# A change to a kernel

A Trainium2 kernel in raw Bass. Each change is traced through the code before it is run; then its result is given, and at the end why.

## The inputs

From the reference program:

~~~python
kernel_name = 'mk_xattn_ffn_d1_seqx_r4_b2c8f8'
~~~

The reference program's inputs, by name, type and shape:

~~~text
x: float32 [16, 128, 512]
ctx_1024: float32 [16, 128, 256]
fside_BxSx2_0: float32 [16, 128, 2]
L0_xattn_Wq: float32 [512, 512]
L0_xattn_Wkv: float32 [256, 1024]
L0_xattn_Wout: float32 [512, 512]
L0_xattn_bout: float32 [512]
L0_ffn_Wc: float32 [1024, 512]
L0_ffn_temperature: float32 []
L0_ffn_genes: float32 [1024, 64]
L0_ffn_Wd: float32 [512, 64]
L0_ffn_Wu: float32 [512, 64]
L0_ffn_norm_w: float32 [512]
L0_ffn_scale: float32 []
~~~

## The kernel

This version passes the check below. Parts that the changes do not touch are left out, as marked.

~~~python
from contextlib import ExitStack
import concourse.bass as bass
from concourse import mybir
P = 128
TILES = 16
DIM, CTX = 512, 256
HEADS, HD = 32, 16
GENES, GD = 1024, 64
TOP = 32
XK, CK, GK = DIM // P, CTX // P, GENES // P
XSLOTS = 6
GROUPS = 4
GH = HEADS // GROUPS
LN_EPS = 1e-5
RMS_EPS = 2.0 ** -23
UNIT = 2048.0
REMOVED = -3.0e38
ROPE_FREQS = [10000.0 ** (-j / 4) for j in range(4)]
TWO_PI_HI, TWO_PI_LO = 6.28125, 6.283185307179586 - 6.28125
f32, f32r = mybir.dt.float32, mybir.dt.float32r
f16, i32 = mybir.dt.float16, mybir.dt.int32
ALU = mybir.AluOpType
ACT = mybir.ActivationFunctionType
def build(nc, x, ctx, pos, wq, wkv, wout, bout, wc, temp, genes, wd, wu, norm_w, scale, out):
    stack = ExitStack()
    with stack:
        def sb(name, shape, dt=f32):
            return stack.enter_context(nc.sbuf_tensor(name, shape, dt))
        def ps(name):
            return stack.enter_context(nc.psum_tensor(name, [P, 1024], f32))
        def sem(name):
            return stack.enter_context(nc.semaphore(name))
        wq_h, wq_l = sb("wq_h", [P, XK, DIM], f32r), sb("wq_l", [P, XK, DIM], f32r)
        wkv_h, wkv_l = sb("wkv_h", [P, CK, 2 * DIM], f32r), sb("wkv_l", [P, CK, 2 * DIM], f32r)
        wout_h, wout_l = sb("wout_h", [P, XK, DIM], f32r), sb("wout_l", [P, XK, DIM], f32r)
        wcT_h, wcT_l = sb("wcT_h", [P, XK, GENES], f32r), sb("wcT_l", [P, XK, GENES], f32r)
        wduT_h, wduT_l = sb("wduT_h", [2 * GD, 2 * DIM], f32r), sb("wduT_l", [GD, 2 * DIM], f32r)
        genes_sb = sb("genes_sb", [P, GK, 2 * GD])
        du_raw = sb("du_raw", [P, 2, XK, 2 * GD])
        bout_sb = sb("bout_sb", [P, DIM])
        norm_sb = sb("norm_sb", [P, XK])
        wc_scale = sb("wc_scale", [P, XK])
        up_scale = sb("up_scale", [P, XK])
        knob = sb("knob", [P, 4])
        minus_half = sb("minus_half", [P, 1])
        ident = sb("ident", [P, P])
        ident16 = sb("ident16", [P, P], f16)
        pos_raw = sb("pos_raw", [TILES, 2 * P])
        cos_t, sin_t = sb("cos_t", [P, TILES * 8]), sb("sin_t", [P, TILES * 8])
        stage_a = sb("stage_a", [P, 4096])
        stage_b = sb("stage_b", [P, 6144])
        wc_raw = stage_a[:, :].rearrange("p (g d) -> p g d", d=DIM)
        wkv_raw = stage_b[:, 0:2048]
        wq_raw = stage_b[:, 2048:4096]
        wout_raw = stage_b[:, 4096:6144]
        probs = [stage_a[:, 0:1024], stage_a[:, 1024:2048]]
        gene_w = stage_a[:, 2048:3072]
        gene_wT = stage_a[:, 3072:4096]
        qk_sb = stage_b[:, 0:1024]
        qk_cos, qk_sin = stage_b[:, 1024:2048], stage_b[:, 2048:3072]
        logit = stage_b[:, 3072:4096]
        rest = stage_b[:, 4096:5120]
        oT_sb = stage_b[:, 5120:6144]
        x_ring = sb("x_ring", [P, XSLOTS * DIM])
        ctx_sb = sb("ctx_sb", [P, CTX])
        xn = sb("xn", [P, DIM])
        xT_h, xT_l = sb("xT_h", [P, DIM], f32r), sb("xT_l", [P, DIM], f32r)
        cT_h, cT_l = sb("cT_h", [P, CTX], f32r), sb("cT_l", [P, CTX], f32r)
        turned = sb("turned", [P, 2 * DIM])
        parts = sb("parts", [P, 2 * HEADS, 4, HD], f16)
        qT, kT = sb("qT", [P, HEADS // 2 * P], f16), sb("kT", [P, HEADS // 2 * P], f16)
        v_ext = sb("v_ext", [P, HEADS, 32])
        attn = sb("attn", [P, DIM])
        aT_h, aT_l = sb("aT_h", [P, DIM], f32r), sb("aT_l", [P, DIM], f32r)
        yn = sb("yn", [P, DIM])
        angle = attn[:, 0:3 * TILES * 8].rearrange("p (n a) -> p n a", n=3)
        turns = yn[:, 0:TILES * 8].bitcast(i32)
        yT_h, yT_l = sb("yT_h", [P, DIM], f32r), sb("yT_l", [P, DIM], f32r)
        down = sb("down", [P, DIM])
        row_max = sb("row_max", [P, HEADS])
        neg_max = sb("neg_max", [P, P], f16)
# ... lines 82 to 94 left out
        score_a, score_b, dense, gene = ps("score_a"), ps("score_b"), ps("dense"), ps("gene")
        s_wq, s_wkv, s_wout, s_wc, s_du, s_small, s_genes, s_pos = (sem(n) for n in (
            "wq_in", "wkv_in", "wout_in", "wc_in", "du_in", "small_in", "genes_in", "pos_in"))
        s_posT = sem("pos_in_psum")
        s_ident = sem("ident_ready")
        s_pool_setup = sem("pool_setup")
        s_setup = sem("dve_setup")
        s_wq_h, s_wkv_h, s_wout_h, s_duT_h = (sem(n) for n in ("wq_h_done", "wkv_h_done", "wout_h_done", "duT_h_done"))
        s_wcT = sem("wcT_in_psum")
        s_duT = sem("duT_in_psum")
        s_trig = sem("trig_ready")
        s_angle, s_scales, s_consts, s_up = (sem(n) for n in (
            "angles_ready", "scales_ready", "constants_ready", "up_weights_scaled"))
        s_split_kv, s_split_q, s_split_out = sem("wkv_split"), sem("wq_split"), sem("wout_split")
        s_split_wcT, s_split_duT = sem("wcT_split"), sem("duT_split")
        s_wcT_h = sem("wcT_h_done")
# ... lines 111 to 115 left out
        s_q, s_k, s_v = sem("q_in_psum"), sem("k_in_psum"), sem("v_in_psum")
        s_q_sb, s_k_sb, s_v_sb = sem("q_read"), sem("k_read"), sem("v_read")
# ... lines 118 to 149 left out
        def slot(t):
            if isinstance(t, int):
                return x_ring[:, (t % XSLOTS) * DIM:(t % XSLOTS + 1) * DIM]
            return x_ring[:, bass.ds((t % XSLOTS) * DIM, DIM)]
        def trig(table, t):
            at = table[:, t * 8:(t + 1) * 8] if isinstance(t, int) else table[:, bass.ds(t * 8, 8)]
            return at.unsqueeze(1).broadcast_to([P, 2 * HEADS, 8])
        q_parts, k_parts = parts[:, 0:HEADS], parts[:, HEADS:2 * HEADS]
        def head_major(t, n):
            return t[:, n * DIM:(n + 1) * DIM].rearrange("p (h d) -> p h d", d=HD)
        def pair_in(n, m):
            at = n * HEADS + 2 * m
            return parts[:, at:at + 2].rearrange("p h l d -> p (h l d)")
        def rows_of(t, head):
            r = 64 * (head % 2)
            return t[r:r + 64, (head // 2) * P:(head // 2 + 1) * P]
# ... lines 166 to 169 left out
        def last_tile(t):
            return isinstance(t, int) and t == TILES - 1
        def first(t):
            return isinstance(t, int) and t == 0
        def hold(eng):
            eng.wait_ge(s_trig, 1)
        def run(eng, begin, filling, iteration, draining):
            begin()
            for i in range(2, 5):
                filling(*(i - n if i >= n else None for n in range(5)))
            with eng.Fori(5, TILES) as i:
                iteration(i, i - 1, i - 2, i - 3, i - 4)
            for i in range(TILES, TILES + 4):
                draining(*(i - n if i - n < TILES else None for n in range(5)))
        @block.sync
        def _(sp):
            def load_x(t):
                if isinstance(t, int):
                    src = x[t]
                else:
                    src = x[bass.ds(t, 1)].rearrange("o p n -> p (o n)")
                sp.dma_start(slot(t), src).then_inc(s_x, 16)
            def load_ctx(t):
                if isinstance(t, int):
                    src = ctx[t]
                else:
                    src = ctx[bass.ds(t, 1)].rearrange("o p n -> p (o n)")
                sp.dma_start(ctx_sb[:], src).then_inc(s_ctx, 16)
# ... lines 198 to 206 left out
            load_ctx(0)
            sp.dma_start(wkv_raw, wkv.rearrange("(k p) n -> p k n", p=P)).then_inc(s_wkv, 16)
            sp.wait_ge(s_x, 16)
            load_x(1)
# ... lines 211 to 220 left out
            def next_x(t):
                loaded, stored = (t + 1) * 16, (t + 2 - XSLOTS) * 16
                sp.wait_ge(s_x, loaded)
                if not isinstance(t, int) or t >= XSLOTS:
                    sp.wait_ge(s_out, stored)
                load_x(t + 1)
            def next_ctx(t):
                sp.wait_ge(s_cT, t + 1)
                load_ctx(t + 1)
            def shift(t):
                sp.wait_ge(s_nmT_sb, t + 1)
                for n, row in enumerate((48, 49, 112, 113)):
                    sp.dma_start(qT[row:row + 1, :],
                                 neg_maxT[n * 16:(n + 1) * 16, :]).then_inc(s_shift, 16)
            def iteration(l, a, b, c, d):
                if l is not None and not (isinstance(l, int) and (l == 0 or l == TILES - 1)):
                    next_x(l)
                if a is not None and not (isinstance(a, int) and a == TILES - 1):
                    next_ctx(a)
                if b is not None:
                    shift(b)
                if d is not None:
                    store(d)
# ... lines 244 to 251 left out
        def _(pool):
# ... lines 253 to 257 left out
            pool.wait_ge(s_pool_setup, 2)
            def ln1(t):
                pool.wait_ge(s_var1, t + 1)
                pool.tensor_tensor(rstd1[:], var1[:], minus_half[:], ALU.pow).then_inc(s_rstd1, 1)
            def add_bout(t):
                hold(pool)
                pool.wait_ge(s_xn, t + 1)
                pool.tensor_tensor(slot(t), slot(t), bout_sb[:], ALU.add).then_inc(s_xb, 1)
            def rope(t, n):
                def halves(m):
                    return m[:, n * DIM:(n + 1) * DIM].rearrange("p (a j) -> p a j", j=8)
                hold(pool)
                pool.wait_ge((s_q_sb, s_k_sb)[n], t + 1)
                if not first(t):
                    pool.wait_ge(s_rot[n], t)
                pool.tensor_tensor(halves(qk_cos), halves(qk_sb), trig(cos_t, t), ALU.mult).then_inc(s_cosm[n], 1)
                pool.tensor_tensor(halves(qk_sin), halves(qk_sb), trig(sin_t, t), ALU.mult).then_inc(s_sinm[n], 1)
            def rope_sum(t, n):
                c = qk_cos[:, n * DIM:(n + 1) * DIM].rearrange("p (two h j) -> p two h j", two=2, j=8)
                s = qk_sin[:, n * DIM:(n + 1) * DIM].rearrange("p (two h j) -> p two h j", two=2, j=8)
                o = turned[:, n * DIM:(n + 1) * DIM].rearrange("p (h two j) -> p h two j", two=2, j=8)
                pool.wait_ge(s_cosm[n], t + 1)
                pool.wait_ge(s_sinm[n], t + 1)
                if not first(t):
                    pool.wait_ge(s_hi[n], t)
                    pool.wait_ge(s_lo[n], t)
                pool.tensor_tensor(o[:, :, 0], c[:, 0], s[:, 1], ALU.subtract)
                pool.tensor_tensor(o[:, :, 1], c[:, 1], s[:, 0], ALU.add).then_inc(s_rot[n], 1)
            def split_lo(t, n):
                pool.wait_ge(s_rot[n], t + 1)
                pool.wait_ge(s_hi[n], t + 1)
                if not first(t):
                    pool.wait_ge(s_tr[2 * n + 1], t)
                to = (q_parts[:, :, 1], k_parts[:, :, 2])[n]
                pool.tensor_tensor(to, head_major(turned, n), (q_parts, k_parts)[n][:, :, 0],
                                   ALU.subtract).then_inc(s_lo[n], 1)
            def ln2(t):
                pool.wait_ge(s_var2, t + 1)
                if not first(t):
                    pool.wait_ge(s_normx, t)
                pool.tensor_tensor(rstd2[:], var2[:], minus_half[:], ALU.pow).then_inc(s_norm2, 1)
            def finish(t):
                hold(pool)
                pool.wait_ge(s_t2, t + 1)
                pool.tensor_tensor(slot(t), slot(t), down[:], ALU.add).then_inc(s_y, 1)
            def iteration(l, a, b, c, d):
                if a is not None:
                    add_bout(a)
                    rope(a, 1)
                    rope(a, 0)
                    rope_sum(a, 0)
                    rope_sum(a, 1)
                    split_lo(a, 0)
                    split_lo(a, 1)
                if d is not None:
                    finish(d)
                if l is not None:
                    ln1(l)
                if b is not None:
                    ln2(b)
            filling = iteration
            def draining(l, a, b, c, d):
                if a is not None:
                    rope(a, 1)
                    rope(a, 0)
                    rope_sum(a, 0)
                    rope_sum(a, 1)
                    split_lo(a, 0)
                    add_bout(a)
                    split_lo(a, 1)
                if d is not None:
                    finish(d)
                if b is not None:
                    ln2(b)
            def begin():
                ln1(0)
                pool.wait_ge(s_split_q, 1)
                rope(0, 1)
                rope_sum(0, 1)
                ln1(1)
                rope(0, 0)
                rope_sum(0, 0)
                split_lo(0, 1)
                split_lo(0, 0)
                pool.wait_ge(s_small, 16 * 4)
                add_bout(0)
            run(pool, begin, filling, iteration, draining)
        @block.scalar
        def _(act):
            act.dma_start(wq_raw, wq.rearrange("(k p) n -> p k n", p=P)).then_inc(s_wq, 16)
            act.dma_start(norm_sb[:], norm_w).then_inc(s_small, 16)
            act.dma_start(knob[:, 0:1], temp.rearrange("(o n) -> o n", o=1).broadcast_to([P, 1])).then_inc(s_small, 16)
            act.dma_start(knob[:, 1:2], scale.rearrange("(o n) -> o n", o=1).broadcast_to([P, 1])).then_inc(s_small, 16)
            act.wait_ge(s_angle, 1)
            nc.scalar.activation(sin_t[:], angle[:, 0], ACT.Sin)
            nc.scalar.activation(cos_t[:], angle[:, 1], ACT.Sin).then_inc(s_trig, 1)
            act.wait_ge(s_wkv, 16)
            for k in range(CK):
                raw = wkv_raw[:, k * 1024:(k + 1) * 1024]
                nc.scalar.activation(wkv_h[:, k, 0:DIM].rearrange("p (two a) -> p two a", two=2),
                                     raw[:, 0:DIM].rearrange("p (a two) -> p two a", two=2), ACT.Copy)
                last = nc.scalar.activation(wkv_h[:, k, DIM:1024], raw[:, DIM:1024], ACT.Copy)
            last.then_inc(s_wkv_h, 1)
            act.wait_ge(s_wq, 16)
            for k in range(XK):
                last = nc.scalar.activation(
                    wq_h[:, k].rearrange("p (two a) -> p two a", two=2),
                    wq_raw[:, k * DIM:(k + 1) * DIM].rearrange("p (a two) -> p two a", two=2),
                    ACT.Copy, scale=0.25)
            last.then_inc(s_wq_h, 1)
            def wout_hi():
                act.wait_ge(s_wout, 16)
                nc.scalar.activation(wout_h[:].rearrange("p k n -> p (k n)"), wout_raw,
                                     ACT.Copy).then_inc(s_wout_h, 1)
            def wcT_hi(k):
                act.wait_ge(s_scales, 1)
                act.wait_ge(s_wcT, k + 1)
                nc.scalar.activation(wcT_h[:, k], wcT_bank[k][:], ACT.Copy,
                                     scale=wc_scale[:, k:k + 1]).then_inc(s_wcT_h, 1)
            def duT_hi():
                act.wait_ge(s_duT, 1)
                nc.scalar.activation(wduT_h[:], score_b[:], ACT.Copy).then_inc(s_duT_h, 1)
            def ctx_hi(t):
                act.wait_ge(s_cT, t + 1)
                if not first(t):
                    act.wait_ge(s_v, t)
                nc.scalar.activation(cT_h[:], dense[:, 512:512 + CTX], ACT.Copy).then_inc(s_cT_h, 1)
            def x_hi(t):
                act.wait_ge(s_xT, t + 1)
                if not first(t):
                    act.wait_ge(s_q, t)
                nc.scalar.activation(xT_h[:], dense[:, 0:DIM], ACT.Copy).then_inc(s_xT_h, 1)
            def read_q(t):
                act.wait_ge(s_q, t + 1)
                if not first(t):
                    act.wait_ge(s_cosm[0], t)
                    act.wait_ge(s_sinm[0], t)
                nc.scalar.activation(qk_sb[:, 0:DIM], dense[:, 0:DIM], ACT.Copy).then_inc(s_q_sb, 1)
            def read_k(t):
                act.wait_ge(s_k, t + 1)
                if not first(t):
                    act.wait_ge(s_cosm[1], t)
                    act.wait_ge(s_sinm[1], t)
                nc.scalar.activation(qk_sb[:, DIM:2 * DIM], dense[:, 512:1024], ACT.Copy).then_inc(s_k_sb, 1)
            def read_v(t):
                act.wait_ge(s_v, t + 1)
                if not first(t):
                    act.wait_ge(s_av[3], t)
                nc.scalar.activation(v_ext[:, :, 0:HD], score_b[:, 0:DIM].rearrange("p (h d) -> p h d", d=HD),
                                     ACT.Copy).then_inc(s_v_sb, 1)
            def split_hi(t, n):
                act.wait_ge(s_rot[n], t + 1)
                if not first(t):
                    act.wait_ge(s_tr[2 * n + 1], t)
                to = (q_parts[:, :, 0:3:2], k_parts[:, :, 0:2])[n]
                nc.scalar.activation(to, head_major(turned, n).unsqueeze(2).broadcast_to([P, HEADS, 2, HD]),
                                     ACT.Copy).then_inc(s_hi[n], 1)
            def read_qkT(t, n):
                act.wait_ge(s_tr[n], t + 1)
# ... lines 417 to 419 left out
                src = dense[:, (n % 2) * 512:(n % 2 + 1) * 512].bitcast(f16)
                nc.scalar.activation(dst, src, ACT.Copy).then_inc(s_trr[n], 1)
            def read_neg_max(t):
                act.wait_ge(s_nmT, t + 1)
                if not first(t):
                    act.wait_ge(s_shift, t * 64)
                nc.scalar.activation(neg_maxT[:], score_a[:, 0:64].bitcast(f16), ACT.Copy).then_inc(s_nmT_sb, 1)
            def exp_group(t, g):
                act.wait_ge(s_st[g], t + 1)
# ... lines 429 to 433 left out
            def read_oT(t, n):
                act.wait_ge(s_av[2 * n + 1], t + 1)
                if not first(t):
                    act.wait_ge(s_o, t)
                nc.scalar.activation(oT_sb[:, n * 512:(n + 1) * 512], dense[:, n * 512:(n + 1) * 512],
                                     ACT.Copy).then_inc(s_oT[n], 1)
            def attn_hi(t):
                act.wait_ge(s_aT, t + 1)
                if not first(t):
                    act.wait_ge(s_proj, t)
                nc.scalar.activation(aT_h[:], gene[:, 0:DIM], ACT.Copy).then_inc(s_aT_h, 1)
            def y_hi(t):
                act.wait_ge(s_yT, t + 1)
                if not first(t):
                    act.wait_ge(s_lg[1], t)
                nc.scalar.activation(yT_h[:], gene[:, 0:DIM], ACT.Copy).then_inc(s_yT_h, 1)
            def read_logits(t, n):
                act.wait_ge(s_lg[n], t + 1)
# ... lines 452 to 454 left out
                nc.scalar.activation(logit[:, n * 512:(n + 1) * 512], gene[:, n * 512:(n + 1) * 512],
                                     ACT.Copy).then_inc(s_lgr[n], 1)
            def gene_exp(t):
                act.wait_ge(s_ntop, t + 1)
                if not first(t):
                    act.wait_ge(s_wT[1], t)
                nc.scalar.activation(gene_w, logit, ACT.Exp, bias=neg_top[:]).then_inc(s_gexp, 1)
            def read_wT(t, n):
                act.wait_ge(s_wT[n], t + 1)
                if not first(t):
                    act.wait_ge(s_eT, t)
                nc.scalar.activation(gene_wT[:, n * 512:(n + 1) * 512], gene[:, n * 512:(n + 1) * 512],
                                     ACT.Copy).then_inc(s_wTr[n], 1)
            def e_hi(t):
                act.wait_ge(s_eT, t + 1)
                if not first(t):
                    act.wait_ge(s_upp, t)
                nc.scalar.activation(eT_h[:], gene[:, 0:P], ACT.Copy).then_inc(s_eT_h, 1)
            def tanh(t):
                act.wait_ge(s_dn, t + 1)
                if not first(t):
                    act.wait_ge(s_y, t)
                act.wait_ge(s_ginv, t + 1)
                nc.scalar.activation(down[:], gene[:, 0:DIM], ACT.Tanh, scale=inv_gene_sum[:]).then_inc(s_tanh, 1)
            def iteration(l, a, b, c, d):
                if a is not None:
                    ctx_hi(a)
                    x_hi(a)
                if c is not None:
                    y_hi(c)
                if a is not None:
                    read_k(a)
                if b is not None:
                    read_neg_max(b)
                if c is not None:
                    read_logits(c, 0)
                    read_logits(c, 1)
                if a is not None:
                    read_q(a)
                if b is not None:
                    exp_group(b, 0)
                    exp_group(b, 1)
                if d is not None:
                    read_wT(d, 0)
                    read_wT(d, 1)
                if b is not None:
                    exp_group(b, 2)
                    read_oT(b, 0)
                    exp_group(b, 3)
                if d is not None:
                    e_hi(d)
                if a is not None:
                    split_hi(a, 0)
                if b is not None:
                    read_oT(b, 1)
                if a is not None:
                    split_hi(a, 1)
                if d is not None:
                    tanh(d)
                if a is not None:
                    read_qkT(a, 0)
                    read_qkT(a, 1)
                if b is not None:
                    attn_hi(b)
                if a is not None:
                    read_qkT(a, 2)
                if c is not None:
                    gene_exp(c)
                if a is not None:
                    read_qkT(a, 3)
                    read_v(a)
            filling = iteration
            def draining(l, a, b, c, d):
                if a is not None:
                    ctx_hi(a)
                    x_hi(a)
                    read_k(a)
                if c is not None:
                    y_hi(c)
                if a is not None:
                    read_q(a)
                if b is not None:
                    read_neg_max(b)
                if c is not None:
                    read_logits(c, 0)
                if a is not None:
                    split_hi(a, 0)
                if c is not None:
                    read_logits(c, 1)
# ... lines 544 to 547 left out
                    read_wT(d, 0)
                    read_wT(d, 1)
                if b is not None:
                    exp_group(b, 2)
                    read_oT(b, 0)
                    exp_group(b, 3)
                if d is not None:
                    e_hi(d)
                if a is not None:
                    split_hi(a, 1)
                if b is not None:
                    read_oT(b, 1)
                if a is not None:
                    read_qkT(a, 0)
                if d is not None:
                    tanh(d)
                if a is not None:
                    read_qkT(a, 1)
                if b is not None:
                    attn_hi(b)
                if a is not None:
                    read_qkT(a, 2)
                    read_v(a)
                    read_qkT(a, 3)
                if c is not None:
                    gene_exp(c)
            def begin():
                ctx_hi(0)
                x_hi(0)
                read_k(0)
                wout_hi()
                read_q(0)
                read_v(0)
                wcT_hi(0)
                split_hi(0, 1)
                wcT_hi(1)
                wcT_hi(2)
                split_hi(0, 0)
                wcT_hi(3)
                duT_hi()
                for n in range(4):
                    read_qkT(0, n)
            run(act, begin, filling, iteration, draining)
        @block.vector
        def _(dve):
            steps = [0]
            def step(instruction):
                instruction.then_inc(s_setup, 1)
                steps[0] += 1
                dve.wait_ge(s_setup, steps[0])
            dve.wait_ge(s_posT, 1)
            by_freq = angle[:, 0].rearrange("p (t c j) -> p t c j", c=2, j=4)
            for j, freq in enumerate(ROPE_FREQS):
                last = nc.vector.tensor_scalar(by_freq[:, :, :, j],
                                               dense[:, 0:2 * TILES].rearrange("p (c t o) -> p (t o) c", c=2, o=1),
                                               freq, None, ALU.mult)
            step(last)
            step(nc.vector.tensor_scalar(turns, angle[:, 0], 1.0 / (TWO_PI_HI + TWO_PI_LO), None, ALU.mult))
            step(nc.vector.scalar_tensor_tensor(angle[:, 0], turns, -TWO_PI_HI, angle[:, 0], ALU.mult, ALU.add))
            step(nc.vector.scalar_tensor_tensor(angle[:, 0], turns, -TWO_PI_LO, angle[:, 0], ALU.mult, ALU.add))
            step(nc.vector.tensor_scalar(angle[:, 0], angle[:, 0], 3.1415925, -3.1415925, ALU.min, ALU.max))
            step(nc.vector.tensor_scalar(angle[:, 2], angle[:, 0], -1.0, None, ALU.mult))
            step(nc.vector.tensor_tensor(angle[:, 1], angle[:, 0], angle[:, 2], ALU.max))
            nc.vector.tensor_scalar(angle[:, 1], angle[:, 1], -1.0, 1.5707963, ALU.mult, ALU.add).then_inc(s_angle, 1)
            dve.wait_ge(s_ident, 1)
            nc.vector.tensor_copy(ident16[:], ident[:])
# ... lines 614 to 618 left out
            def scales():
                dve.wait_ge(s_small, 16 * 4)
                step(nc.vector.tensor_scalar(knob[:, 2:3], knob[:, 0:1], 0.1, None, ALU.max))
                step(nc.vector.reciprocal(knob[:, 2:3], knob[:, 2:3]))
                nc.vector.tensor_scalar(wc_scale[:], norm_sb[:], knob[:, 2:3], None, ALU.mult).then_inc(s_scales, 1)
                step(nc.vector.tensor_scalar(up_scale[:], norm_sb[:], knob[:, 1:2], None, ALU.mult))
            def scale_up():
                dve.wait_ge(s_du, 64)
                nc.vector.tensor_tensor(du_raw[:, 1], du_raw[:, 1],
                                        up_scale[:].unsqueeze(2).broadcast_to([P, XK, 2 * GD]),
                                        ALU.mult).then_inc(s_up, 1)
            def wout_lo():
                dve.wait_ge(s_wout_h, 1)
                nc.vector.tensor_tensor(wout_l[:].rearrange("p k n -> p (k n)"), wout_raw,
                                        wout_h[:].rearrange("p k n -> p (k n)").bitcast(f32),
                                        ALU.subtract).then_inc(s_split_out, 1)
            def wcT_lo(k):
                dve.wait_ge(s_wcT_h, k + 1)
                nc.vector.scalar_tensor_tensor(wcT_l[:, k], wcT_bank[k][:], wc_scale[:, k:k + 1],
                                               wcT_h[:, k].bitcast(f32), ALU.mult,
                                               ALU.subtract).then_inc(s_split_wcT, 1)
            def duT_lo():
                dve.wait_ge(s_duT_h, 1)
                nc.vector.tensor_tensor(wduT_l[:], score_b[0:GD, :], wduT_h[0:GD].bitcast(f32),
                                        ALU.subtract).then_inc(s_split_duT, 1)
            def norm1_stats(t):
                dve.wait_ge(s_ident, 1)
                dve.wait_ge(s_x, (t + 1) * 16)
                nc.vector.bn_stats(bn1[:], slot(t)).then_inc(s_bn1, 1)
                dve.wait_ge(s_ident, 1)
                dve.wait_ge(s_bn1, t + 1)
                nc.vector.bn_aggr(mv1[:], bn1[:]).then_inc(s_mv1, 1)
                dve.wait_ge(s_mv1, t + 1)
                nc.vector.tensor_scalar(var1[:], mv1[:, 1:2], LN_EPS, None, ALU.add).then_inc(s_var1, 1)
            def norm1_apply(t):
                dve.wait_ge(s_rstd1, t + 1)
                if not first(t):
                    dve.wait_ge(s_xT, t)
                nc.vector.tensor_scalar(xn[:], slot(t), mv1[:, 0:1], rstd1[:], ALU.subtract,
                                        ALU.mult).then_inc(s_xn, 1)
            def ctx_lo(t):
                dve.wait_ge(s_cT_h, t + 1)
                nc.vector.tensor_tensor(cT_l[:], dense[:, 512:512 + CTX], cT_h[:].bitcast(f32),
                                        ALU.subtract).then_inc(s_cT_l, 1)
            def x_lo(t):
                dve.wait_ge(s_xT_h, t + 1)
                nc.vector.tensor_tensor(xT_l[:], dense[:, 0:DIM], xT_h[:].bitcast(f32),
                                        ALU.subtract).then_inc(s_xT_l, 1)
            def group_max(t, g):
                dve.wait_ge(s_sc[g], t + 1)
                if g == 0 and not first(t):
                    dve.wait_ge(s_nml, t)
                nc.vector.tensor_reduce(row_max[:].rearrange("p (odd m) -> p odd m", odd=2)[:, :, 4 * g:4 * g + 4],
                                        score_of[g][:].rearrange("p (odd m k) -> p odd m k", odd=2, k=P),
                                        mybir.AxisListType.X, ALU.max).then_inc(s_mx[g], 1)
            def negate_max(t):
# ... lines 675 to 679 left out
                if not first(t):
                    dve.wait_ge(s_nmT, t)
                nc.vector.tensor_scalar(high, maxima, -1.0 / UNIT, None, ALU.mult).then_inc(s_nmh, 1)
                dve.wait_ge(s_nmh, t + 1)
                nc.vector.scalar_tensor_tensor(low, maxima, -1.0 / UNIT, high, ALU.mult, ALU.subtract).then_inc(s_nml, 1)
            def normalise(t):
                o = score_b[:].rearrange("p (h e) -> p h e", e=32)
# ... lines 687 to 691 left out
                nc.vector.tensor_tensor(attn[:].rearrange("p (h d) -> p h d", d=HD), o[:, :, 0:HD],
                                        inv_sum[:].unsqueeze(2).broadcast_to([P, HEADS, HD]),
                                        ALU.mult).then_inc(s_attn, 1)
            def attn_lo(t):
                dve.wait_ge(s_aT_h, t + 1)
                nc.vector.tensor_tensor(aT_l[:], gene[:, 0:DIM], aT_h[:].bitcast(f32),
                                        ALU.subtract).then_inc(s_aT_l, 1)
            def residual(t):
                dve.wait_ge(s_proj, t + 1)
                dve.wait_ge(s_xb, t + 1)
                nc.vector.tensor_tensor(slot(t), gene[:, 512:1024], slot(t), ALU.add).then_inc(s_x1, 1)
            def norm2_stats(t):
                hold(dve)
                dve.wait_ge(s_x1, t + 1)
                nc.vector.bn_stats(bn2[:], slot(t)).then_inc(s_bn2, 1)
                hold(dve)
                dve.wait_ge(s_bn2, t + 1)
                nc.vector.bn_aggr(mv2[:], bn2[:]).then_inc(s_mv2, 1)
                dve.wait_ge(s_mv2, t + 1)
                nc.vector.tensor_scalar(var2[:], mv2[:, 1:2], 1.0 + RMS_EPS, RMS_EPS * LN_EPS, ALU.mult,
                                        ALU.add).then_inc(s_var2, 1)
            def norm2_apply(t):
                dve.wait_ge(s_norm2, t + 1)
                if not first(t):
                    dve.wait_ge(s_yT, t)
                nc.vector.tensor_scalar(yn[:], slot(t), mv2[:, 0:1], rstd2[:], ALU.subtract,
                                        ALU.mult).then_inc(s_yn, 1)
            def y_lo(t):
                dve.wait_ge(s_yT_h, t + 1)
                nc.vector.tensor_tensor(yT_l[:], gene[:, 0:DIM], yT_h[:].bitcast(f32),
                                        ALU.subtract).then_inc(s_yT_l, 1)
            def keep_norm(t):
                dve.wait_ge(s_norm2, t + 1)
# ... lines 725 to 745 left out
            def negate_top(t):
                dve.wait_ge(s_top[0], t + 1)
                if not first(t):
                    dve.wait_ge(s_gexp, t)
                nc.vector.tensor_scalar(neg_top[:], top[:, 0:1], -1.0, None, ALU.mult).then_inc(s_ntop, 1)
            def mask(t):
                dve.wait_ge(s_rem[3], t + 1)
                dve.wait_ge(s_gexp, t + 1)
                nc.vector.scalar_tensor_tensor(gene_w, rest, REMOVED, gene_w, ALU.is_equal, ALU.mult,
                                               accum_out=gene_sum[:]).then_inc(s_gw, 1)
                dve.wait_ge(s_gw, t + 1)
                if not first(t):
                    dve.wait_ge(s_tanh, t)
                nc.vector.reciprocal(inv_gene_sum[:], gene_sum[:]).then_inc(s_ginv, 1)
                dve.wait_ge(s_ginv, t + 1)
                dve.wait_ge(s_normx, t + 1)
                if not first(t):
                    dve.wait_ge(s_t2, t)
                nc.vector.tensor_tensor(up_factor[:], normx[:, 1:2], inv_gene_sum[:], ALU.mult).then_inc(s_upf, 1)
            def e_lo(t):
                dve.wait_ge(s_eT_h, t + 1)
                if not first(t):
                    dve.wait_ge(s_upp, t)
                nc.vector.tensor_copy(eT_hl[0:GD], eT_h[0:GD].bitcast(f32))
                nc.vector.tensor_tensor(eT_hl[GD:2 * GD], gene[GD:2 * GD, 0:P],
                                        eT_h[GD:2 * GD].bitcast(f32), ALU.subtract).then_inc(s_eT_l, 1)
            def combine(t):
                dve.wait_ge(s_tanh, t + 1)
                dve.wait_ge(s_normx, t + 1)
                nc.vector.scalar_tensor_tensor(down[:], slot(t), normx[:, 0:1], down[:], ALU.subtract,
                                               ALU.mult).then_inc(s_t1, 1)
                dve.wait_ge(s_t1, t + 1)
                dve.wait_ge(s_upp, t + 1)
                dve.wait_ge(s_upf, t + 1)
                nc.vector.scalar_tensor_tensor(down[:], down[:], up_factor[:], gene[:, 512:1024], ALU.mult,
                                               ALU.mult).then_inc(s_t2, 1)
            norm1_stats(0)
            norm1_apply(0)
            dve.wait_ge(s_wkv_h, 1)
            for k in range(CK):
                raw = wkv_raw[:, k * 1024:(k + 1) * 1024]
                nc.vector.tensor_tensor(wkv_l[:, k, 0:DIM].rearrange("p (two a) -> p two a", two=2),
                                        raw[:, 0:DIM].rearrange("p (a two) -> p two a", two=2),
                                        wkv_h[:, k, 0:DIM].bitcast(f32).rearrange("p (two a) -> p two a", two=2),
                                        ALU.subtract)
                last = nc.vector.tensor_tensor(wkv_l[:, k, DIM:1024], raw[:, DIM:1024],
                                               wkv_h[:, k, DIM:1024].bitcast(f32), ALU.subtract)
            last.then_inc(s_split_kv, 1)
            ctx_lo(0)
            dve.wait_ge(s_wq_h, 1)
            for k in range(XK):
                last = nc.vector.scalar_tensor_tensor(
                    wq_l[:, k].rearrange("p (two a) -> p two a", two=2),
                    wq_raw[:, k * DIM:(k + 1) * DIM].rearrange("p (a two) -> p two a", two=2), 0.25,
                    wq_h[:, k].bitcast(f32).rearrange("p (two a) -> p two a", two=2), ALU.mult, ALU.subtract)
            last.then_inc(s_split_q, 1)
            def iteration(l, a, b, c, d):
                if b is not None:
                    group_max(b, 0)
                if c is not None:
                    norm2_apply(c)
                if a is not None:
                    ctx_lo(a)
                if b is not None:
                    group_max(b, 1)
                if c is not None:
                    y_lo(c)
                if b is not None:
                    group_max(b, 2)
                    group_max(b, 3)
                    negate_max(b)
                if d is not None:
                    mask(d)
                if a is not None:
                    x_lo(a)
                if c is not None:
                    find_top(c, 0)
                    remove_top(c, 0)
                    find_top(c, 1)
                    negate_top(c)
                if l is not None:
                    norm1_stats(l)
                if c is not None:
                    remove_top(c, 1)
                    find_top(c, 2)
                if d is not None:
                    e_lo(d)
                if c is not None:
                    remove_top(c, 2)
                    find_top(c, 3)
                if b is not None:
                    normalise(b)
                if d is not None:
                    combine(d)
                if b is not None:
                    attn_lo(b)
                if c is not None:
                    remove_top(c, 3)
                    keep_norm(c)
                if l is not None:
                    norm1_apply(l)
                if b is not None:
                    residual(b)
                    norm2_stats(b)
            filling = iteration
            def draining(l, a, b, c, d):
                if a is not None:
                    ctx_lo(a)
                if b is not None:
                    group_max(b, 0)
# ... lines 856 to 859 left out
                if a is not None:
                    x_lo(a)
                if b is not None:
                    group_max(b, 2)
# ... lines 864 to 868 left out
                if d is not None:
                    mask(d)
                if c is not None:
                    find_top(c, 0)
                    remove_top(c, 0)
                    find_top(c, 1)
                    remove_top(c, 1)
                if d is not None:
                    e_lo(d)
                if c is not None:
                    find_top(c, 2)
                    negate_top(c)
                    remove_top(c, 2)
                if b is not None:
                    normalise(b)
                if d is not None:
                    combine(d)
                if b is not None:
                    attn_lo(b)
                if c is not None:
                    find_top(c, 3)
                    keep_norm(c)
                    remove_top(c, 3)
                if b is not None:
                    residual(b)
                    norm2_stats(b)
            def begin():
                x_lo(0)
                scales()
                norm1_stats(1)
                wcT_lo(0)
                scale_up()
                norm1_apply(1)
                wcT_lo(1)
                for k in range(2, 4):
                    wcT_lo(k)
                wout_lo()
                duT_lo()
            run(dve, begin, filling, iteration, draining)
        @block.tensor
        def _(pe):
            pe.wait_ge(s_ident, 1)
            pe.wait_ge(s_pos, 16)
            for c in range(2):
                last = nc.tensor.transpose(dense[:, c * TILES:(c + 1) * TILES], pos_raw[:, c:2 * P:2],
                                           ident[0:TILES, 0:TILES])
            last.then_inc(s_posT, 1)
            def wcT(k):
                pe.wait_ge(s_wc, 16)
                if k == 3:
                    pe.wait_ge(s_split_wcT, 1)
                for g in range(GK):
                    last = nc.tensor.transpose(wcT_bank[k][:, g * P:(g + 1) * P], wc_raw[:, g, k * P:(k + 1) * P], ident[:])
                last.then_inc(s_wcT, 1)
            def duT():
                pe.wait_ge(s_up, 1)
                pe.wait_ge(s_split_wcT, 2)
                for n in range(2):
                    for k in range(XK):
                        last = nc.tensor.transpose(score_b[:, n * DIM + k * P:n * DIM + (k + 1) * P],
                                                   du_raw[:, n, k], ident[:])
# ... lines 930 to 939 left out
            def columns(w, at):
                return lambda k: w[:, k, at:at + 512]
            def transpose_x(t):
                pe.wait_ge(s_xn, t + 1)
                if not first(t):
                    pe.wait_ge(s_trr[2], t)
                for k in range(XK):
                    last = nc.tensor.transpose(dense[:, k * P:(k + 1) * P], xn[:, k * P:(k + 1) * P], ident[:])
                last.then_inc(s_xT, 1)
            def transpose_ctx(t):
                pe.wait_ge(s_ctx, (t + 1) * 16)
                if not first(t):
                    pe.wait_ge(s_trr[3], t)
                for k in range(CK):
                    last = nc.tensor.transpose(dense[:, 512 + k * P:512 + (k + 1) * P],
                                               ctx_sb[:, k * P:(k + 1) * P], ident[:])
                last.then_inc(s_cT, 1)
            def project_q(t):
                pe.wait_ge(s_xT_h, t + 1)
                pe.wait_ge(s_xT_l, t + 1)
                three_pass(dense[:, 0:512], (xT_h, xT_l), (columns(wq_h, 0), columns(wq_l, 0)),
                           XK).then_inc(s_q, 1)
            def project_k(t):
                pe.wait_ge(s_cT_h, t + 1)
                pe.wait_ge(s_cT_l, t + 1)
                three_pass(dense[:, 512:1024], (cT_h, cT_l), (columns(wkv_h, 0), columns(wkv_l, 0)),
                           CK).then_inc(s_k, 1)
            def project_v(t):
                if not first(t):
                    pe.wait_ge(s_attn, t)
                three_pass(score_b[:, 0:512], (cT_h, cT_l), (columns(wkv_h, 512), columns(wkv_l, 512)),
                           CK).then_inc(s_v, 1)
            def transpose_qk(t, n):
                if n == 0:
# ... lines 974 to 1008 left out
            def transpose_neg_max(t):
                pe.wait_ge(s_nmh, t + 1)
                pe.wait_ge(s_nml, t + 1)
                nc.tensor.transpose(score_a[:, 0:64].bitcast(f16), neg_max[:], ident16[:]).then_inc(s_nmT, 1)
# ... lines 1013 to 1053 left out
            def project_out(t):
                pe.wait_ge(s_aT_h, t + 1)
                pe.wait_ge(s_aT_l, t + 1)
                if not isinstance(t, int) or t >= 2:
                    pe.wait_ge(s_t2, t - 1)
                three_pass(gene[:, 512:1024], (aT_h, aT_l), (columns(wout_h, 0), columns(wout_l, 0)),
                           XK).then_inc(s_proj, 1)
            def transpose_y(t):
                pe.wait_ge(s_yn, t + 1)
                for k in range(XK):
                    last = nc.tensor.transpose(gene[:, k * P:(k + 1) * P], yn[:, k * P:(k + 1) * P], ident[:])
                last.then_inc(s_yT, 1)
            def logits(t, n):
# ... lines 1067 to 1069 left out
                three_pass(gene[:, n * 512:(n + 1) * 512], (yT_h, yT_l),
                           (columns(wcT_h, n * 512), columns(wcT_l, n * 512)), XK).then_inc(s_lg[n], 1)
            def transpose_w(t, n):
                pe.wait_ge(s_gw, t + 1)
# ... lines 1074 to 1095 left out
            def iteration(l, a, b, c, d):
                if b is not None:
                    scores(b, 0)
                    scores(b, 1)
                if a is not None:
                    transpose_ctx(a)
                    transpose_x(a)
                if b is not None:
                    scores(b, 2)
                if c is not None:
                    transpose_y(c)
                if a is not None:
                    project_k(a)
                if b is not None:
                    scores(b, 3)
                if c is not None:
                    logits(c, 0)
                if b is not None:
                    transpose_neg_max(b)
                if c is not None:
                    logits(c, 1)
                if a is not None:
                    project_q(a)
                if b is not None:
                    scoresT(b, 0)
                if d is not None:
                    transpose_w(d, 0)
                if b is not None:
                    scoresT(b, 1)
                if d is not None:
                    transpose_w(d, 1)
                if b is not None:
                    values(b, 0)
                    scoresT(b, 2)
                    values(b, 1)
                    scoresT(b, 3)
                if d is not None:
                    express(d)
                if b is not None:
                    values(b, 2)
                    values(b, 3)
                if d is not None:
                    down_up(d)
                if b is not None:
                    transpose_o(b)
                if a is not None:
                    transpose_qk(a, 0)
                    transpose_qk(a, 1)
                if b is not None:
                    transpose_attn(b)
                if a is not None:
                    transpose_qk(a, 2)
                    transpose_qk(a, 3)
                if b is not None:
                    project_out(b)
                if a is not None:
                    project_v(a)
            filling = iteration
            def draining(l, a, b, c, d):
# ... lines 1155 to 1168 left out
                if a is not None:
                    project_q(a)
                if b is not None:
                    transpose_neg_max(b)
# ... lines 1173 to 1184 left out
                    values(b, 0)
                    scoresT(b, 2)
                    values(b, 1)
                    scoresT(b, 3)
                if d is not None:
                    express(d)
                if b is not None:
                    values(b, 2)
                if a is not None:
                    transpose_qk(a, 0)
                if b is not None:
                    values(b, 3)
                if d is not None:
                    down_up(d)
                if b is not None:
                    transpose_o(b)
                if a is not None:
                    transpose_qk(a, 1)
                    transpose_qk(a, 2)
                if b is not None:
                    transpose_attn(b)
                if a is not None:
                    project_v(a)
                    transpose_qk(a, 3)
                if b is not None:
                    project_out(b)
            def begin():
                transpose_ctx(0)
                transpose_x(0)
                pe.wait_ge(s_consts, 1)
                pe.wait_ge(s_split_kv, 1)
                project_k(0)
                pe.wait_ge(s_split_q, 1)
                project_q(0)
                project_v(0)
                wcT(0)
                pe.wait_ge(s_v_sb, 1)
                wcT(1)
                wcT(2)
                wcT(3)
                duT()
                for n in range(4):
                    transpose_qk(0, n)
                pe.wait_ge(s_genes, 32)
                pe.wait_ge(s_split_out, 1)
                pe.wait_ge(s_split_wcT, 4)
                pe.wait_ge(s_split_duT, 1)
            run(pe, begin, filling, iteration, draining)
NAMES = ['x', 'ctx_1024', 'fside_BxSx2_0', 'L0_xattn_Wq', 'L0_xattn_Wkv', 'L0_xattn_Wout', 'L0_xattn_bout',
         'L0_ffn_Wc', 'L0_ffn_temperature', 'L0_ffn_genes', 'L0_ffn_Wd', 'L0_ffn_Wu', 'L0_ffn_norm_w',
         'L0_ffn_scale']
def kernel(**inputs):
    import numpy as np
    import concourse.bacc as bacc
    from concourse.bass_utils import run_bass_kernel_spmd
    nc = bacc.Bacc("TRN2", target_bir_lowering=False, num_devices=1)
    arrays, args = {}, []
    for name in NAMES:
        a = np.ascontiguousarray(inputs[name])
        a = a.reshape(a.shape or (1,))
        if name == 'L0_ffn_norm_w':
            a = np.ascontiguousarray(a.reshape(XK, P).T)
        arrays[name + "_dram"] = a
        args.append(nc.dram_tensor(name + "_dram", a.shape, mybir.dt.from_np(a.dtype), kind="ExternalInput").ap())
    out = nc.dram_tensor("out_dram", (TILES, P, DIM), f32, kind="ExternalOutput").ap()
# ... lines 1250 to 1253 left out
~~~

## The check

Each version is built for the chip and then run in the instruction-level simulator with its race detector on. The run must end, and the outputs must be finite and agree with the reference within bounds. A version can fail by a data race, a semaphore race, a deadlock, NaN or inf, wrong values, a read of memory that it has not written, or a refusal by the build. The simulator fills memory that was never written with NaN and refuses most reads of bytes that still belong to an earlier tile.

## Change 1, to the kernel above

~~~diff
--- before.py
+++ after.py
@@ -50,8 +50,8 @@
         stage_a = sb("stage_a", [P, 4096])
         stage_b = sb("stage_b", [P, 6144])
         wc_raw = stage_a[:, :].rearrange("p (g d) -> p g d", d=DIM)
-        wkv_raw = stage_b[:, 0:2048]
-        wq_raw = stage_b[:, 2048:4096]
+        wq_raw = stage_b[:, 0:2048]
+        wkv_raw = stage_b[:, 2048:4096]
         wout_raw = stage_b[:, 4096:6144]
         probs = [stage_a[:, 0:1024], stage_a[:, 1024:2048]]
         gene_w = stage_a[:, 2048:3072]
@@ -331,14 +331,14 @@
                     ln2(b)
             def begin():
                 ln1(0)
-                pool.wait_ge(s_split_q, 1)
+                pool.wait_ge(s_split_kv, 1)
+                rope(0, 0)
+                rope_sum(0, 0)
+                ln1(1)
                 rope(0, 1)
                 rope_sum(0, 1)
-                ln1(1)
-                rope(0, 0)
-                rope_sum(0, 0)
+                split_lo(0, 0)
                 split_lo(0, 1)
-                split_lo(0, 0)
                 pool.wait_ge(s_small, 16 * 4)
                 add_bout(0)
             run(pool, begin, filling, iteration, draining)
@@ -351,13 +351,6 @@
             act.wait_ge(s_angle, 1)
             nc.scalar.activation(sin_t[:], angle[:, 0], ACT.Sin)
             nc.scalar.activation(cos_t[:], angle[:, 1], ACT.Sin).then_inc(s_trig, 1)
-            act.wait_ge(s_wkv, 16)
-            for k in range(CK):
-                raw = wkv_raw[:, k * 1024:(k + 1) * 1024]
-                nc.scalar.activation(wkv_h[:, k, 0:DIM].rearrange("p (two a) -> p two a", two=2),
-                                     raw[:, 0:DIM].rearrange("p (a two) -> p two a", two=2), ACT.Copy)
-                last = nc.scalar.activation(wkv_h[:, k, DIM:1024], raw[:, DIM:1024], ACT.Copy)
-            last.then_inc(s_wkv_h, 1)
             act.wait_ge(s_wq, 16)
             for k in range(XK):
                 last = nc.scalar.activation(
@@ -365,6 +358,14 @@
                     wq_raw[:, k * DIM:(k + 1) * DIM].rearrange("p (a two) -> p two a", two=2),
                     ACT.Copy, scale=0.25)
             last.then_inc(s_wq_h, 1)
+            def split_wkv():
+                act.wait_ge(s_wkv, 16)
+                for k in range(CK):
+                    raw = wkv_raw[:, k * 1024:(k + 1) * 1024]
+                    nc.scalar.activation(wkv_h[:, k, 0:DIM].rearrange("p (two a) -> p two a", two=2),
+                                         raw[:, 0:DIM].rearrange("p (a two) -> p two a", two=2), ACT.Copy)
+                    last = nc.scalar.activation(wkv_h[:, k, DIM:1024], raw[:, DIM:1024], ACT.Copy)
+                last.then_inc(s_wkv_h, 1)
             def wout_hi():
                 act.wait_ge(s_wout, 16)
                 nc.scalar.activation(wout_h[:].rearrange("p k n -> p (k n)"), wout_raw,
@@ -572,17 +573,18 @@
                 if c is not None:
                     gene_exp(c)
             def begin():
+                x_hi(0)
                 ctx_hi(0)
-                x_hi(0)
+                split_wkv()
+                read_q(0)
                 read_k(0)
                 wout_hi()
-                read_q(0)
                 read_v(0)
+                split_hi(0, 0)
                 wcT_hi(0)
+                wcT_hi(1)
                 split_hi(0, 1)
-                wcT_hi(1)
                 wcT_hi(2)
-                split_hi(0, 0)
                 wcT_hi(3)
                 duT_hi()
                 for n in range(4):
@@ -781,6 +783,15 @@
                                                ALU.mult).then_inc(s_t2, 1)
             norm1_stats(0)
             norm1_apply(0)
+            dve.wait_ge(s_wq_h, 1)
+            for k in range(XK):
+                last = nc.vector.scalar_tensor_tensor(
+                    wq_l[:, k].rearrange("p (two a) -> p two a", two=2),
+                    wq_raw[:, k * DIM:(k + 1) * DIM].rearrange("p (a two) -> p two a", two=2), 0.25,
+                    wq_h[:, k].bitcast(f32).rearrange("p (two a) -> p two a", two=2), ALU.mult, ALU.subtract)
+            last.then_inc(s_split_q, 1)
+            x_lo(0)
+            ctx_lo(0)
             dve.wait_ge(s_wkv_h, 1)
             for k in range(CK):
                 raw = wkv_raw[:, k * 1024:(k + 1) * 1024]
@@ -791,14 +802,6 @@
                 last = nc.vector.tensor_tensor(wkv_l[:, k, DIM:1024], raw[:, DIM:1024],
                                                wkv_h[:, k, DIM:1024].bitcast(f32), ALU.subtract)
             last.then_inc(s_split_kv, 1)
-            ctx_lo(0)
-            dve.wait_ge(s_wq_h, 1)
-            for k in range(XK):
-                last = nc.vector.scalar_tensor_tensor(
-                    wq_l[:, k].rearrange("p (two a) -> p two a", two=2),
-                    wq_raw[:, k * DIM:(k + 1) * DIM].rearrange("p (a two) -> p two a", two=2), 0.25,
-                    wq_h[:, k].bitcast(f32).rearrange("p (two a) -> p two a", two=2), ALU.mult, ALU.subtract)
-            last.then_inc(s_split_q, 1)
             def iteration(l, a, b, c, d):
                 if b is not None:
                     group_max(b, 0)
@@ -893,7 +896,6 @@
                     residual(b)
                     norm2_stats(b)
             def begin():
-                x_lo(0)
                 scales()
                 norm1_stats(1)
                 wcT_lo(0)
@@ -1209,13 +1211,13 @@
                 if b is not None:
                     project_out(b)
             def begin():
+                transpose_x(0)
                 transpose_ctx(0)
-                transpose_x(0)
                 pe.wait_ge(s_consts, 1)
+                pe.wait_ge(s_split_q, 1)
+                project_q(0)
                 pe.wait_ge(s_split_kv, 1)
                 project_k(0)
-                pe.wait_ge(s_split_q, 1)
-                project_q(0)
                 project_v(0)
                 wcT(0)
                 pe.wait_ge(s_v_sb, 1)
~~~

### Trace

1. Diff in order.
 - Hunk 1 swaps views: `wq_raw` becomes stage_b 0:2048 and `wkv_raw` 2048:4096.
 - Hunk 2, Pool begin: the wait becomes `s_split_kv`. Rope n=0 runs before `ln1(1)` and n=1 after it; `split_lo(0, 0)` goes before `split_lo(0, 1)`.
 - Hunks 3 and 4, ScalarE: the wkv high copy moves into `split_wkv()`, behind the wq copy.
 - Hunk 5, ScalarE begin: x_hi, ctx_hi, split_wkv, read_q, read_k, wout_hi, read_v, split_hi(0,0), wcT_hi(0), wcT_hi(1), split_hi(0,1), wcT_hi(2), wcT_hi(3), duT_hi.
 - Hunks 6 to 8, VectorE: the wq low split, `x_lo(0)` and `ctx_lo(0)` now precede the wkv low split; `x_lo(0)` leaves begin.
 - Hunk 9, TensorE begin: x transposes before ctx, `project_q(0)` before `project_k(0)`, with their split waits.

2. View swap, sizes. wq is XK*DIM = 4*512 = 2048 columns; wkv is CK*1024 = 2048. Both fit their new halves, and both DMAs use the names. Aliases: `qk_sb` 0:1024 and `qk_cos` 1024:2048 now lie on wq_raw; `qk_sin` 2048:3072 and `logit` 3072:4096 lie on wkv_raw. Each first overwrite needs its raw readers finished.

3. Can `read_q(0)` write stage_b 0:512 while wq_raw is being read? It waits `s_q` >= 1. `project_q(0)` follows `pe.wait_ge(s_split_q, 1)`, incremented by the last of four VectorE reads of wq_raw. Those waited on `s_wq_h`, incremented by ScalarE's last copy, itself behind `s_wq` 16. DMA, ScalarE and VectorE are all covered, since VectorE is a strict FIFO and the increment sits on the fourth read. `read_k(0)` writes 512:1024 later on the same engine and waits `s_k` 1, whose matmuls follow q's.

4. Can Pool overwrite raw weights too early? `rope(0, 0)` writes qk_cos 1024:1536 (wq_raw) and qk_sin 2048:2560 (wkv_raw); `rope(0, 1)` writes 1536:2048 and 2560:3072. Both follow `pool.wait_ge(s_split_kv, 1)`. That increment is on the last wkv subtraction, which comes after the wq subtractions in VectorE's queue and after `s_wkv_h`. The old wait on `s_split_q` would no longer cover wkv_raw, because q is now split first; the replaced wait is the one needed.

5. `logit` first write: `read_logits(0, n)` waits `s_lg[n]` 1. TensorE reaches any logits only after `pe.wait_ge(s_split_wcT, 4)`, and VectorE increments that four times after the wkv split. ScalarE's own wkv reads are behind `s_wkv_h`, which VectorE waited on. The columns 3072:4096 are free by then.

6. PSUM `dense`: two 2 KiB banks, columns 0:512 and 512:1024. The pos transposes wrote columns 0:32 and VectorE read them. `transpose_x(0)` is now first; can it overwrite those columns early? It waits `s_xn` 1, incremented by `norm1_apply(0)`, behind the angle arithmetic in VectorE's program. `transpose_ctx(0)` writes the other bank while x_hi and x_lo read the first. project_q writes bank 0 after `s_xT_h` and `s_xT_l`; ctx_hi and ctx_lo meanwhile read bank 1. project_k writes bank 1 after `s_cT_h` and `s_cT_l`, while read_q reads bank 0. No two engines share a bank unordered here.

7. `project_v(0)` has no wait of its own on cT or wkv. It needs cT_h, cT_l, wkv_h and wkv_l, all covered by the waits of `project_k(0)` and `s_split_kv`, still in front of it. Had q come between k and v, or k after v, this would matter; the order is q, k, v.

8. `wcT_bank` is defined in left-out lines. wcT(0) follows project_v with no printed read-completion wait, as before. Is some protection lost if that bank is `dense`? The old code did not wait there for the q or k read either, and the passing version therefore cannot have relied on one through this path: old read_q and read_k sat behind `s_q` and `s_k`, unordered with wcT(0). So bank 0 is not `dense` on that reasoning. wcT(1) and later follow `s_v_sb` 1; read_v remains behind both read_q and read_k on ScalarE, so that value still implies both reads.

9. Deadlock, start-up part. Pool `ln1(0)` needs `s_var1` 1 from `norm1_stats(0)`; norm1_apply(0) then gives `s_xn` 1. TensorE transposes x, then ctx (`s_ctx` 16, loaded by SP ahead of wkv). ScalarE has passed the wq copy and does x_hi, then ctx_hi. VectorE: the wq split needs `s_wq_h`, x_lo needs `s_xT_h` 1, ctx_lo needs `s_cT_h` 1; all come from ScalarE before split_wkv. split_wkv needs `s_wkv` 16 only. Then TensorE gets `s_split_q`, runs project_q, gets `s_split_kv`, runs k and v. Nothing points back.

10. Deadlock, weaving of Pool, ScalarE and VectorE. After read_q, Pool does rope(0,0) and rope_sum(0,0), giving `s_rot[0]` 1. Next `ln1(1)` needs `s_var1` 2; VectorE's `norm1_stats(1)` comes right after `scales()` and before wcT_lo(0), needing `s_x` 32 and `s_small` 64. VectorE norm1_apply(1) needs `s_rstd1` 2 from that ln1. ScalarE's split_hi(0,0) needs only `s_rot[0]`, so wcT_hi(0) follows and frees wcT_lo(0). wcT_hi(1) needs `s_wcT` 2, issued after `s_v_sb`, already given. split_hi(0,1) needs `s_rot[1]` 1: Pool rope(0,1) with `s_k_sb` 1, already given. wcT_hi(2) needs `s_wcT` 3. wcT(3) needs `s_split_wcT` 1 and duT needs 2, which VectorE gives after `s_wcT_h` 1 and 2. Pool's split_lo(0,0) then split_lo(0,1) need `s_hi[0]` and `s_hi[1]`, in ScalarE's new order. It runs out.

11. `x_ring` and loads: SP's left-out start-up lines may wait on `s_cT` before reloading ctx. `s_cT` 1 now needs x[0] loaded, and the printed `sp.wait_ge(s_x, 16)` follows its load, so that chain moves. The exact left-out waits are unseen.

12. Steady state: the first filling trip has l=2, a=1, b=0. Pool rope(1,1) waits `s_rot[1]` >= 1, ctx_hi(1) `s_v` >= 1, x_hi(1) `s_q` >= 1; start-up leaves each at 1, as before. A middle trip t=8 and the last, a=15, use unchanged bodies and counts, since every counter was incremented the same number of times. transpose_qk's waits are left out; `s_hi` and `s_lo` are still incremented once each per n.

13. Values and names: the three-pass operands and the 0.25 scale are unchanged. `split_wkv` is defined before begin runs, and x_lo and ctx_lo are defined above their new calls. rstd1 is rewritten by ln1(1) only after `s_var1` 2, later than norm1_apply(0) in VectorE's queue.

14. Weighing: no fault was found. The riskiest new access is Pool's first `qk_sin` write over wkv_raw, closed by `pool.wait_ge(s_split_kv, 1)`. The forecast is a pass, with residual doubt in the left-out start-up lines.

Verdict before the run: it passes the check (chance of passing: 93 in 100).

### Result

The version passed the check. It also gave the right result on a Trainium2 chip.

## Why change 1 passed

A near version failed with a data race:

~~~text
RaceCondition: Single-core race (core 0)
WRITE(stage_b) without proper synchronization with prior op READ(stage_b) which is DVE instruction #28, but this WRITE is only synchronized with DVE instructions through #26.
Prior Instruction I-1075 : DVE TensorTensor wait:S[wkv_h_done]>=1 out=[dt.float32r@wkv_l_set:[[2048, 128], [1, 512]]] in=[dt.float32@stage_b_set:[[6144, 128], [1, 2], [2, 256]], dt.float32@wkv_h_set:[[2048, 128], [1, 512]]] op=AluOpType.subtract 
Current Instruction I-511 : ACT Activation wait:S[q_in_psum]>=1 out=[dt.float32@stage_b_set:[[6144, 128], [1, 512]]] in=[dt.float32@dense_set:[[1024, 128], [1, 512]], 0, 1, 0] func=ActivationFunctionType.Copy  update:S[q_read]++1
~~~

From that version to this one:

~~~diff
--- before.py
+++ after.py
@@ -51,6 +51,6 @@
         stage_b = sb("stage_b", [P, 6144])
         wc_raw = stage_a[:, :].rearrange("p (g d) -> p g d", d=DIM)
-        wkv_raw = stage_b[:, 0:2048]
-        wq_raw = stage_b[:, 2048:4096]
+        wq_raw = stage_b[:, 0:2048]
+        wkv_raw = stage_b[:, 2048:4096]
         wout_raw = stage_b[:, 4096:6144]
         probs = [stage_a[:, 0:1024], stage_a[:, 1024:2048]]
~~~

The new order splits wq before wkv, so `read_q(0)` may write `qk_sb[:, 0:DIM]`, stage_b 0:512, while VectorE still subtracts from `wkv_raw`. Its wait `s_q` proves what `project_q(0)` waited for: `s_split_q`, so `wq_raw` has been read, and `s_xT_l`, so `x_lo(0)` is done. Both come before the kv split in VectorE's queue.

The line `wq_raw = stage_b[:, 0:2048]` keeps this right, because the bytes overwritten then belong to the weights already finished. `read_k(0)` writes 512:1024 in the same half. Pool reaches 1024:2048 and 2048:3072 only after `pool.wait_ge(s_split_kv, 1)`.

The near version differs only in those two view lines, with `wkv_raw` at 0:2048. Its message names the ACT write of 512 columns after `wait:S[q_in_psum]>=1` and a DVE subtraction reading stage_b as [1, 2], [2, 256] after `wkv_h_done`. The write was synchronized with DVE only through #26, and the read was #28.

In the original kernel `wkv_raw` also lay at 0:2048, but there the kv split preceded the q split in VectorE's queue, so `s_split_q` covered both. The deciding rule, that a compute write needs a wait implying every earlier read of its bytes by another engine, comes from the message; the coverage comes from the code. This version also gave the right result on the chip; the near version on a chip is not run.

The trace in hindsight. The forecast was right. Step 3 decided it: `s_q` leads through `s_split_q` to the last of four VectorE reads of `wq_raw`, which now holds 0:2048. The near version's message confirms that this chain covers no wkv read. Step 4 closed the Pool writes correctly; the wait it calls needed is `s_split_kv`.

Step 7 holds a false remark: "Had q come between k and v" would not matter, since the original order was k, q, v and it passed; `project_v(0)` needs only to follow `project_k(0)` and the `s_split_kv` wait. Its conclusion for the new order stands. Step 8 rests on an inference: "So bank 0 is not `dense` on that reasoning" infers a left-out definition from the passing version. Step 11 leaves the start-up loads open. The pass settles for the simulator that neither spot races or deadlocks there, and the chip run gave the right result, though it does not show which bank `wcT_bank[0]` is.

To carry over. When two set-up stages that read raw weights are swapped in order while later buffers alias those weights, recheck for each first overwrite that its wait implies the last read of exactly those bytes; the aliases may have to swap with the order.
